# A change to a kernel

A Trainium2 kernel in Tile. Each change is traced through the code before it is run; then its result is given, and at the end why.

## The inputs

From the reference program:

~~~python
kernel_name = 'mk_flamingo_gated_d4_seqx_r4_1f1cdb'
~~~

The reference program's inputs, by name, type and shape:

~~~text
x: float32 [1, 2048, 256]
ctx_1024: float32 [1, 1601, 256]
mask_BxS2_if0: int32 [1, 1601]
mask_BxSxS2_bf0: bool [1, 2048, 1601]
mask_BxS2_bf0: bool [1, 1601]
g_xattn: float32 [4]
g_ffn: float32 [4]
L0_xattn_Wk: float32 [256, 256]
L0_xattn_bk: float32 [256]
L0_xattn_Wv: float32 [256, 256]
L0_xattn_bv: float32 [256]
L0_xattn_Wq: float32 [256, 256]
L0_xattn_bq: float32 [256]
L0_xattn_Woff: float32 [80, 256]
L0_xattn_boff: float32 [80]
L0_xattn_Wo: float32 [256, 256]
L0_xattn_bo: float32 [256]
L0_ffn_w1: float32 [1024, 256]
L0_ffn_conv_w: float32 [1024, 1, 3]
L0_ffn_conv_b: float32 [1024]
L0_ffn_w2: float32 [256, 1024]
L1_xattn_Wq: float32 [256, 256]
L1_xattn_bq: float32 [256]
L1_xattn_Wk: float32 [256, 256]
L1_xattn_bk: float32 [256]
L1_xattn_Wv: float32 [256, 256]
L1_xattn_bv: float32 [256]
L1_xattn_Wo: float32 [256, 256]
L1_xattn_bo: float32 [256]
L1_ffn_w_gate: float32 [1024, 256]
L1_ffn_w_up: float32 [1024, 256]
L1_ffn_w_down: float32 [256, 1024]
L2_xattn_Wq: float32 [256, 256]
L2_xattn_Wk: float32 [256, 256]
L2_xattn_Wv: float32 [256, 256]
L2_xattn_Wo: float32 [256, 256]
L2_ffn_shared_w1: float32 [1024, 256]
L2_ffn_shared_b1: float32 [1024]
L2_ffn_shared_w2: float32 [256, 1024]
L2_ffn_shared_b2: float32 [256]
L2_ffn_router_w: float32 [8, 256]
L2_ffn_router_b: float32 [8]
L2_ffn_spec_w1: float32 [8, 1024, 256]
L2_ffn_spec_b1: float32 [8, 1024]
L2_ffn_spec_w2: float32 [8, 256, 1024]
L2_ffn_spec_b2: float32 [8, 256]
L3_xattn_Wq: float32 [256, 256]
L3_xattn_Wkv: float32 [256, 512]
L3_xattn_Wout: float32 [256, 256]
L3_xattn_bout: float32 [256]
L3_ffn_router_w: float32 [8, 256]
L3_ffn_w1: float32 [8, 1024, 256]
L3_ffn_b1: float32 [8, 1024]
L3_ffn_w2: float32 [8, 256, 1024]
L3_ffn_b2: float32 [8, 256]
~~~

## The kernel

This version passes the check below. Parts that the changes do not touch are left out, as marked.

~~~python
from contextlib import ExitStack
import concourse.bass as bass
import concourse.tile as tile
from concourse import mybir
from concourse.masks import make_causal_mask, make_identity
from concourse._compat import with_exitstack
F32 = mybir.dt.float32
F32R = mybir.dt.float32r
F16 = mybir.dt.float16
BF16 = mybir.dt.bfloat16
I32 = mybir.dt.int32
U32 = mybir.dt.uint32
U8 = mybir.dt.uint8
AF = mybir.ActivationFunctionType
ALU = mybir.AluOpType
AX = mybir.AxisListType
P = 128
S = 2048
S2 = 1601
D = 256
H = 16
HD = 16
NK = 5
HK = H * NK
FF = 1024
NE = 8
NC = S // P
EPS = 1e-5
NEG = -1e30
MAGIC = 12582912.0
VW = 17
VT = 4 * VW + 16
SW = (S2 + 3) // 4
TROWS = S2 + 3
K2 = S2 + 7
NCK = (S2 + P - 1) // P
AUX, AUXB, PADROW = 0, 4, 8
NTB = 13
WROW = 8 * FF
NT = (2 * S + NE * (P - 1)) // P
XS = 256.0
PB = 8
PAIRS = {1: 0, 2: 0, 3: 0}
BLOCKS = (256, 512, 512, 512, 256)
ORDER = [(1, 0), (1, 1), (2, 0), (1, 2), (2, 1), (1, 3), (2, 2), (1, 4), (2, 3), (2, 4)]
CONVS = {(1, 0, 0): [0], (1, 1, 0): [1], (2, 0, 0): [2], (2, 1, 0): [3], (2, 2, 0): [4]}
EARLY = 2
@with_exitstack
def flamingo_kernel(ctx: ExitStack, tc: tile.TileContext, a: dict, out: bass.AP):
    nc = tc.nc
    const = ctx.enter_context(tc.tile_pool(name="const", bufs=1))
    res = ctx.enter_context(tc.tile_pool(name="res", bufs=1))
    sm = ctx.enter_context(tc.tile_pool(name="sm", bufs=2))
    dram = ctx.enter_context(tc.tile_pool(name="dram", bufs=1, space=bass.MemoryType.DRAM))
    banks = {}
    def psum_phase(scope, **tags):
        banks["pool"] = scope.enter_context(
            tc.tile_pool(name="psum", bufs=1, space=bass.MemoryType.PSUM)
        )
        banks["tags"] = tags
    def ps_one(name, tag="ms"):
        return banks["pool"].tile([P, 512], F32, tag=tag, name=name, bufs=banks["tags"][tag])
    def row(pool, ap, n, name, tag=None):
        t = pool.tile([P, n], ap.dtype, tag=tag or name, name=name)
        nc.sync.dma_start(t, ap.partition_broadcast(P))
        return t
    def load(pool, ap, name, tag=None, bufs=None):
        t = pool.tile(list(ap.shape), ap.dtype, tag=tag or name, name=name, bufs=bufs)
        nc.sync.dma_start(t, ap)
        return t
    class Tokens:
        turn = 0
        def renew(self):
            self.turn += 1
            self.tiles = [
                res.tile([P, 4, D], F32, tag=f"x{b}", name=f"x{b}_{self.turn}") for b in range(4)
            ]
        def block(self, b):
            return self.tiles[b]
        def load(self, b, src):
            nc.sync.dma_start(
                self.tiles[b],
                src[4 * b * P : 4 * (b + 1) * P, :].rearrange("(c p) d -> p c d", p=P),
            )
        def __call__(self, c):
            return self.tiles[c // 4][:, c % 4, :]
    x = Tokens()
    x.renew()
    ident = const.tile([P, P], F32, tag="ident", name="ident")
    make_identity(nc, ident)
    ident_b = const.tile([P, P], BF16, tag="ident_b", name="ident_b")
    nc.vector.tensor_copy(ident_b, ident)
    ident_h = const.tile([P, P], F16, tag="ident_h", name="ident_h")
    nc.vector.tensor_copy(ident_h, ident)
    cmask = const.tile([P, P], BF16, tag="cmask", name="cmask")
    make_causal_mask(nc, cmask, mask_val=NEG)
    cmaskT = const.tile([P, P], BF16, tag="cmaskT", name="cmaskT")
    nc.gpsimd.memset(cmaskT, 0.0)
    nc.gpsimd.affine_select(
        out=cmaskT, in_=cmaskT, compare_op=ALU.is_ge, fill=NEG, base=0,
        pattern=[[1, P]], channel_multiplier=-1,
    )
    before_b = const.tile([P, P], BF16, tag="before_b", name="before_b")
    nc.gpsimd.memset(before_b, 1.0)
    nc.gpsimd.affine_select(
        out=before_b, in_=before_b, compare_op=ALU.is_gt, fill=0.0, base=0,
        pattern=[[1, P]], channel_multiplier=-1,
    )
    ones_b = const.tile([P, P], BF16, tag="ones_b", name="ones_b")
    nc.gpsimd.memset(ones_b, 1.0)
    gates = const.tile([P, 8], F32, tag="gates", name="gates")
    nc.sync.dma_start(gates[:, 0:4], a["g_xattn"].partition_broadcast(P))
    nc.sync.dma_start(gates[:, 4:8], a["g_ffn"].partition_broadcast(P))
    nc.scalar.activation(gates, gates, AF.Tanh)
    def gate_x(i):
        return gates[:, i : i + 1]
    def gate_f(i):
        return gates[:, 4 + i : 5 + i]
    def add_gated(pool, c, o, gate, bias=None):
        nc.vector.scalar_tensor_tensor(x(c), o, gate, x(c), ALU.mult, ALU.add)
        if bias is not None:
            nc.vector.tensor_tensor(x(c), x(c), bias, ALU.add)
    def gated_row(pool, ap, gate, name):
        t = row(pool, ap, D, name)
        nc.vector.tensor_scalar(t, t, gate, None, ALU.mult)
        return t
    def rsqrt(out_, v, n, name):
        y = sm.tile([P, n], F32, tag=f"rsy{n}", name=f"rsy_{name}")
        t = sm.tile([P, n], F32, tag=f"rst{n}", name=f"rst_{name}")
        yi = y.bitcast(I32)
        nc.vector.tensor_scalar(yi, v.bitcast(I32), 1, None, ALU.logical_shift_right)
        nc.vector.tensor_scalar(yi, yi, -1.0, float(0x5F3759DF), ALU.mult, ALU.add)
        for k in range(3):
            nc.vector.scalar_tensor_tensor(t, y, -0.5, y, ALU.mult, ALU.mult)
            nc.vector.tensor_tensor(t, t, v, ALU.mult)
            nc.vector.scalar_tensor_tensor(
                out_ if k == 2 else y, t, 1.5, y, ALU.add, ALU.mult
            )
    def normed(pool, c0, n, name, tag="xn", out_=None, scale=None):
        mv = sm.tile([P, n, 2], F32, tag=f"mv{n}", name=f"mv_{name}")
        for i in range(n):
            st = sm.tile([P, 6], F32, tag="bnst", name=f"bnst_{name}_{i}")
            nc.vector.bn_stats(st, x(c0 + i))
            nc.vector.bn_aggr(mv[:, i, :], st)
        v = sm.tile([P, n], F32, tag=f"va{n}", name=f"va_{name}")
        rstd = sm.tile([P, n], F32, tag=f"rstd{n}", name=f"rstd_{name}")
        nc.vector.tensor_scalar(v, mv[:, :, 1], EPS, None, ALU.add)
        rsqrt(rstd, v, n, name)
        if scale is not None:
            nc.vector.tensor_scalar(rstd, rstd, scale, None, ALU.mult)
        xn = pool.tile([P, n, D], F32, tag=tag, name=f"xn_{name}", bufs=1) if out_ is None else out_
        for i in range(n):
            nc.vector.tensor_scalar(
                xn[:, i, :], x(c0 + i), mv[:, i, 0:1], rstd[:, i : i + 1],
                ALU.subtract, ALU.mult,
            )
        return xn
    def turned(xT, xn, n, name, tag="ms"):
        for dd in range(2):
            pt = ps_one(f"lnT_{name}_{dd}", tag)
            for i in range(n):
                nc.tensor.transpose(
                    pt[:, i * P : (i + 1) * P], xn[:, i, dd * P : (dd + 1) * P], ident
                )
            nc.scalar.copy(xT[:, dd, : n * P], pt[:, : n * P])
    def quantised(outs, ins, pool, name, width):
        n = len(ins)
        am = sm.tile([P, n, 2], F32, tag=f"am{n}", name=f"am_{name}")
# ... lines 169 to 180 left out
    def ternary(out_, w, name, ones):
        ws = const.tile([P, 2], F32, tag=f"ws_{name}", name=f"ws_{name}")
# ... lines 183 to 196 left out
    kd = {
        li: dram.tile([H, 64, K2 + (S if li == 3 else 0)], F32, tag=f"kd{li}", name=f"kd{li}")
        for li in (1, 2, 3)
    }
    md = dram.tile([S, K2], BF16, tag="md", name="md")
    vd = {
        li: dram.tile(
            [4, P, NCK + (NC if li == 3 else 0), VT], F32, tag=f"vd{li}", name=f"vd{li}"
        )
        for li in (1, 2, 3)
# ... lines 207 to 211 left out
    def aux_rows(pool):
        t = pool.tile([P, 8], F32, tag="auxc", name="auxc")
        ti = pool.tile([P, 2], I32, tag="auxi", name="auxi")
# ... lines 215 to 227 left out
    def keys(pool, li, w, bias, src, s0, n_all, at, last=0, tag="st"):
        for ee in range(2):
            hi = pool.tile([P, n_all + last], F32R, tag="khi", name=f"khi{li}_{ee}_{at}", bufs=1)
            lo = pool.tile([P, n_all + last], F32R, tag="klo", name=f"klo{li}_{ee}_{at}", bufs=1)
# ... lines 232 to 260 left out
    def value_tiles(pool, n=3):
        ts = []
        for i in range(n):
            t = pool.tile([P, 4, VT], F32, tag=f"vt{i}", name=f"vt{i}")
            nc.vector.memset(t, 0.0)
            nc.vector.memset(
                t[:, :, 0 : 4 * VW].rearrange("p g (j e) -> p g j e", e=VW)[:, :, :, HD], 1.0
            )
            ts.append(t)
        return ts
    def values(ts, li, w, bias, src, s0, n_all, ci0, tag="st"):
        for i in range((n_all + P - 1) // P):
            kp = min(P, n_all - i * P)
# ... lines 274 to 289 left out
    table = dram.tile([H * TROWS, 64], F32, tag="table", name="table")
    def table_setup(pool):
        return (
            load(pool, a["L0_wk"], "wk0", tag="wk"), row(pool, a["L0_bk"], D, "bk0"),
            load(pool, a["L0_wv"], "wv0", tag="wv"), row(pool, a["L0_bv"], D, "bv0"),
        )
    def gather_table(pool, cT, w):
        wk, bk, wv, bv = w
        tab3 = table.rearrange("(h r) e -> r h e", h=H)
        zero = pool.tile([2, H, 32], F32, tag="zero", name="zero")
# ... lines 300 to 304 left out
        for kc in range(NCK):
            k0 = kc * P
            kp = min(P, S2 - k0)
            kv = pool.tile([P, H, 32], F32, tag="kv", name=f"kv_{kc}", bufs=6)
            pt = ps_one(f"pkv_{kc}", "st")
            for i, (w, bias) in enumerate(((wk, bk), (wv, bv))):
                for dd in range(2):
# ... lines 312 to 324 left out
    def sampled_setup(pool):
# ... lines 326 to 334 left out
        mi = pool.tile([P, S2], I32, tag="mi", name="mi")
# ... lines 336 to 338 left out
        ln = pool.tile([P, 4], F32, tag="ln", name="ln")
        L, rL, nL, nan = (ln[:, i : i + 1] for i in range(4))
# ... lines 341 to 346 left out
        def counted(n, pattern, base, cm, name):
            ti = pool.tile([P, n], I32, tag="ti", name=f"{name}_i")
            view = ti if len(pattern) == 1 else ti.rearrange("p (h k) -> p h k", k=NK)
            nc.gpsimd.iota(view, pattern=pattern, base=base, channel_multiplier=cm)
            t = pool.tile([P, n], F32, tag=name, name=name)
            nc.vector.tensor_copy(t, ti)
            return t
# ... lines 354 to 359 left out
    NU = 4
    hu, ku = H // NU, HK // NU
    NI = D + 3 * HK
    items = dram.tile([NC, P, NI], F32, tag="items", name="items")
    def sampled_in(pool, w, c, it=None):
        xn = normed(pool, c, 1, f"s{c}", tag="xn0")
        xT = pool.tile([P, 2, P], F32, tag="xT0", name=f"xT0_{c}")
# ... lines 367 to 372 left out
        qT = pool.tile([P, 2, P], F32, tag="qT0", name=f"qT0_{c}")
# ... lines 374 to 390 left out
        if not kept:
            it = pool.tile([P, NI], F32, tag="it0", name=f"it0_{c}", bufs=2)
# ... lines 393 to 402 left out
        off = pool.tile([P, HK], F32, tag="off", name=f"off_{c}")
        nc.vector.tensor_tensor(off, po[:, :HK], w["boff"], ALU.add)
        nc.vector.tensor_scalar(off, off, w["tok"][:, c : c + 1], None, ALU.add)
        whole = pool.tile([P, HK], I32, tag="whole", name=f"whole_{c}")
        f0 = pool.tile([P, HK], F32, tag="f0", name=f"f0_{c}")
        f1 = pool.tile([P, HK], F32, tag="f1", name=f"f1_{c}")
# ... lines 409 to 430 left out
    def item_tile(s2, c):
        return s2.tile([P, NI], F32, tag="it", name=f"it_{c}", bufs=2)
    def sampled_rows(s2, c, it=None):
# ... lines 434 to 438 left out
        for u in range(NU):
            g = s2.tile([P, ku, 64], F32, tag="g", name=f"g_{c}_{u}", bufs=NU + 1)
# ... lines 441 to 450 left out
    def sampled_out(s2, w, c, it, gs):
        q4 = it[:, 0:D]
        ww = it[:, D : D + 2 * HK].rearrange("p (k n) -> p k n", n=2)
        sc = s2.tile([P, HK, 2], F32, tag="sc", bufs=1, name=f"sc_{c}")
        n10 = 2 * NK
        for u in range(NU):
            pr = s2.tile([P, hu, n10, HD], F32, tag="pr", bufs=1, name=f"pr_{c}_{u}")
# ... lines 458 to 467 left out
        s1 = sm.tile([P, H, NK], F32, tag="s1", name=f"s1_{c}", bufs=2)
# ... lines 469 to 471 left out
        mx = sm.tile([P, H], F32, tag="scm", name=f"scm_{c}", bufs=2)
        mxb = mx.unsqueeze(2).to_broadcast([P, H, NK])
        nc.vector.tensor_reduce(mx, s1, AX.X, ALU.max)
        nc.vector.tensor_tensor(s1, s1, mxb, ALU.subtract)
        nc.scalar.activation(s1, s1, AF.Exp)
        nc.vector.tensor_reduce(mx, s1, AX.X, ALU.add)
        nc.vector.reciprocal(mx, mx)
        nc.vector.tensor_tensor(s1, s1, mxb, ALU.mult)
        nc.vector.tensor_tensor(
# ... lines 481 to 483 left out
        cx = s2.tile([P, H, HD], F32, tag="cx", bufs=5, name=f"cx_{c}")
        wf = ww.rearrange("p k n -> p (k n)")
        for u in range(NU):
            pr = s2.tile([P, hu, n10, HD], F32, tag="pr", bufs=1, name=f"pv_{c}_{u}")
# ... lines 488 to 497 left out
    def sampled_add(pool, w, c):
# ... lines 499 to 504 left out
        cxT = pool.tile([P, 2, P], F32, tag="cxT", bufs=1, name=f"cxTs_{c}")
# ... lines 506 to 512 left out
    def conv_setup(f0, pool, ones):
        w = {"xs": {}}
        for n, dt in (("w1", F16), ("w2", BF16)):
            raw = load(pool, a[f"L0_{n}"], f"L0{n}", tag="fw", bufs=1)
            w[n] = f0.tile(list(raw.shape), dt, tag=f"L0{n}q", name=f"L0{n}q")
            w["s" + n] = ternary(w[n], raw, f"l0{n}", ones)
        w["cw"] = load(f0, a["conv_w"], "cw")
        w["cb"] = load(f0, a["conv_b"], "cb")
        nc.vector.tensor_scalar(w["cw"], w["cw"], w["sw1"], 1.0 / XS, ALU.mult, ALU.mult)
        w["g2"] = const.tile([P, 1], F32, tag="g2c", name="g2c")
        nc.vector.tensor_tensor(w["g2"], w["sw2"], gate_f(0), ALU.mult)
        return w
    def block_of(c):
        return next((t0, n) for t0, n in blocks if t0 <= c * P < t0 + n)
    def strip(fp, w, c):
        t0, n = block_of(c)
        if t0 not in w["xs"]:
            t = fp.tile([P, 4, 514], F16, tag="xs", name=f"xs_{t0}", bufs=2)
            w["xs"][t0] = t
            if t0 == 0:
                nc.vector.memset(t[:, :, 0:1], 0.0)
            if t0 + n == S:
                nc.vector.memset(t[:, :, n + 1 : n + 2], 0.0)
        return w["xs"][t0], c * P - t0 + 1
    def conv_in(fp, w, c):
        xn = normed(fp, c, 1, f"c{c}")[:, 0, :]
        am = sm.tile([P, 2], F32, tag="amc", name=f"amc_{c}")
# ... lines 540 to 546 left out
        xh = fp.tile([P, 2, D], F16, tag="xh16", name=f"xh16_{c}")
# ... lines 548 to 558 left out
        t0, n = block_of(c)
        if c * P == t0 and c > 0:
            t, at = strip(fp, w, c - 1)
            nc.scalar.copy(t[:, :, at + P : at + P + 1], p4[:, :, 0:1])
        if (c + 1) * P == t0 + n and c < NC - 1:
            t, at = strip(fp, w, c + 1)
            nc.scalar.copy(t[:, :, at - 1 : at], p4[:, :, P - 1 : P])
    def conv_chunk(fp, w, c):
        xs, at = strip(None, w, c)
        hT = fp.tile([P, 8, P], F32, tag="hTc", name=f"hTc_{c}")
# ... lines 569 to 591 left out
        h = fp.tile([P, FF], F32, tag="fh", name=f"ch_{c}")
# ... lines 593 to 598 left out
        q = fp.tile([P, FF], BF16, tag="fq", name=f"chq_{c}")
# ... lines 600 to 602 left out
    def down(fp, c, q, w2, coef, name):
        hT = fp.tile([P, 8, P], BF16, tag="fhT", name=f"{name}hT_{c}")
# ... lines 605 to 616 left out
    def gated_setup(f0, pool, ones):
        w, s = {}, {}
        for n in ("wg", "wu", "wd"):
            raw = load(pool, a[f"L1_{n}"], f"L1{n}", tag="fw", bufs=1)
            w[n] = f0.tile(list(raw.shape), BF16, tag=f"L1{n}q", name=f"L1{n}q")
            s[n] = ternary(w[n], raw, f"l1{n}", ones)
        k = const.tile([P, 2], F32, tag="l1k", name="l1k")
# ... lines 624 to 629 left out
    def gated_chunk(fp, w, c):
        xn = normed(fp, c, 1, f"g{c}")
        q = fp.tile([P, D], BF16, tag="xqb", bufs=1, name=f"gqb_{c}")
# ... lines 633 to 639 left out
        xT = fp.tile([P, 2, P], BF16, tag="xTg", bufs=1, name=f"xTg_{c}")
        nc.scalar.copy(xT.rearrange("p d n -> p (d n)"), pt[:, :D])
        h = fp.tile([P, FF], F32, tag="fh", name=f"gh_{c}")
        for nh in range(2):
            hs = slice(nh * 512, nh * 512 + 512)
            r = fp.tile([P, 512], F32, tag="gr", name=f"gr_{c}_{nh}")
# ... lines 646 to 656 left out
        t = sm.tile([P, 4], F32, tag="gt", name=f"gt_{c}")
# ... lines 658 to 666 left out
        q = fp.tile([P, FF], BF16, tag="fq", name=f"ghq_{c}")
# ... lines 668 to 670 left out
    xnd = dram.tile([S, D], F32, tag="xnd", name="xnd")
    xd = dram.tile([S, D], F32, tag="xd", name="xd")
    xbuf = dram.tile([NT * P, D], F32, tag="xbuf", name="xbuf")
    ybuf = dram.tile([NT * P, D], F32, tag="ybuf", name="ybuf")
    hot = [const.tile([P, NC, NE], F32, tag=f"hot{k}", name=f"hot{k}") for k in range(2)]
    wk = const.tile([P, NC, 2], F32, tag="wk", name="wk")
    pos = const.tile([P, 2, NC], I32, tag="pos", name="pos")
    tbs = const.tile([P, 2 * NE + 1, NTB], F32, tag="tbs", name="tbs")
    slot = {2: 0, 3: NE + 1}
    def expert_of(li, e):
        kind, i = ("s", ...) if e == NE else ("e", e)
        return [a[f"L{li}_{kind}{w}"][i] for w in ("w1", "w2", "b1")]
    def clear_rows(pool):
        z = pool.tile([P, D], F32, tag="zrow", name="zrow")
        nc.vector.memset(z, 0.0)
        for t in range(NT):
            nc.sync.dma_start(xbuf[t * P : (t + 1) * P, :], z)
    def expert_scales(pool, tag, n, bufs):
        n_e = 2 * NE + 1
        work = pool.tile([P, hu * 2 * NK * HD], F32, tag="pr", name="scwork", bufs=1)
        used = [0]
        def part(k):
            used[0] += k
            return work[:, used[0] - k : used[0]]
        m4 = part(4 * n_e).rearrange("p (i k) -> p i k", k=2)
        for li, e in [(2, e) for e in range(NE + 1)] + [(3, e) for e in range(NE)]:
# ... lines 697 to 699 left out
            for i, w in enumerate((w1, w2)):
                w = w.rearrange("p c n -> p (c n)")
                for k in range(2):
                    r = pool.tile([P, n], F32, tag=tag, name=f"sc{s}_{i}_{k}", bufs=bufs)
# ... lines 704 to 708 left out
        def rest():
# ... lines 710 to 719 left out
            nc.tensor.transpose(pt[0:n3, 0:P], mf, ident)
            mx = part(P)[0:n3]
            nc.vector.tensor_reduce(mx[:, 0:1], pt[0:n3, 0:P], AX.X, ALU.max)
            dg = part(n3)[0:n3]
            nc.vector.tensor_scalar(dg, ident[0:n3, 0:n3], mx[:, 0:1], None, ALU.mult)
            nc.vector.memset(mx, 1.0)
            nc.tensor.matmul(pt[:, P : P + n3], mx, dg, start=True, stop=True)
            nc.vector.tensor_copy(mf, pt[:, P : P + n3])
            nc.vector.scalar_tensor_tensor(m[:, 2, :], m[:, 0, :], 256.0, m[:, 2, :], ALU.mult, ALU.add)
# ... lines 729 to 744 left out
    def router_setup(pool, li):
        w = {"li": li, "nb": NE + 1 if li == 2 else NE, "eps": 0.0 if li == 2 else 1e-8}
        w["rw"] = load(pool, a[f"L{li}_rw"], f"L{li}rw")
        w["rb"] = row(pool, a["L2_rb"], NE, "L2rb") if li == 2 else None
        w["rank"] = pool.tile([P, NE], F32, tag="rank", name=f"L{li}rank")
        ranki = pool.tile([P, NE], I32, tag="ranki", name=f"L{li}ranki")
        nc.gpsimd.iota(ranki, pattern=[[-1, NE]], base=NE, channel_multiplier=0)
        nc.vector.tensor_copy(w["rank"], ranki)
        return w
    def route(pool, w, c0, n, tags, ps):
        li, nb = w["li"], w["nb"]
        L = f"L{li}r{c0}"
        bs = slice(c0, c0 + n)
        r = sm.tile([P, 4, NE], F32, tag="rr", name=f"{L}r", bufs=1)[:, :n, :]
        for i in range(n):
# ... lines 760 to 767 left out
            xT = pool.tile([P, 2, P], F32, tag=tags[0], name=f"{L}xT_{i}", bufs=1)
# ... lines 769 to 780 left out
        m = sm.tile([P, 4, 3], F32, tag="rm", name=f"{L}m", bufs=1)[:, :n, :]
        def wide(i):
            return m[:, :, i : i + 1].to_broadcast([P, n, NE])
# ... lines 784 to 808 left out
        cb = sm.tile([P, 4, NE + 1], F32, tag="rc", name=f"{L}c", bufs=1)[:, :n, :]
# ... lines 810 to 817 left out
        b2 = pool.tile([nb, D], F32, tag=tags[1], name=f"{L}b2", bufs=1)
# ... lines 819 to 821 left out
        for i in range(n):
# ... lines 823 to 825 left out
            ct = pool.tile([nb, P], F32, tag=tags[2], name=f"{L}ct_{i}", bufs=1)
# ... lines 827 to 834 left out
    def positions(li, t):
        L = f"L{li}"
        used = [0]
        def part(*shape):
            n = 1
            for d in shape:
                n *= d
            v = t[:, used[0] : used[0] + n]
            used[0] += n
            assert used[0] <= 1024
            return v.rearrange("p (a b) -> p a b", a=shape[0]) if len(shape) == 2 else v
# ... lines 846 to 848 left out
        i8 = sm.tile([P, NE], I32, tag="i8", name=f"{L}i8", bufs=1)
        cnt = sm.tile([P, NC, NE], BF16, tag="cnt", name=f"{L}cnt", bufs=1)
        nc.vector.tensor_tensor(cnt, hot[0], hot[1], ALU.add)
        pc = ps_one(f"{L}pc", "ac")
        cf = cnt.rearrange("p c e -> p (c e)")
        nc.tensor.matmul(pc[:, 0:n1], before_b, cf, start=True, stop=True)
# ... lines 855 to 882 left out
        ti = sm.tile([1, NT], I32, tag="ti", name=f"{L}ti", bufs=1)
# ... lines 884 to 894 left out
    def rows_of(c, k):
        return bass.IndirectOffsetOnAxis(ap=pos[:, k, c : c + 1].bitcast(U32), axis=0)
    def split_weights(li, e, dst):
        s = slot[li] + e
        for i, w in enumerate(expert_of(li, e)[:2]):
            w = w.rearrange("p c n -> p (c n)")
            d = dst[i].rearrange("p (a n) -> p a n", a=2)
            for k in range(2):
# ... lines 903 to 905 left out
                r = res.tile([P, FF], F32, tag=f"x{j}", name=f"raw{li}_{e}_{i}_{k}")
# ... lines 907 to 912 left out
    def hidden(pool, nm, w1, tb, xr):
        w1 = w1.rearrange("p (a d f) -> p a d f", a=2, d=2)
        xh = pool.tile([P, 2, 2, P], F16, tag="xh", name=f"xh{nm}", bufs=2)
# ... lines 916 to 921 left out
        hh = pool.tile([P, 2, 8, P], F16, tag="hh", name=f"hh{nm}", bufs=2)
        for f0 in range(0, 8, 4):
            ph = ps_one(f"eh{nm}_{f0}", "mx").rearrange("p (f n) -> p f n", n=P)
            h = pool.tile([P, 4, P], F32, tag="eh", name=f"h{nm}_{f0}", bufs=2)
            for f in range(4):
# ... lines 927 to 943 left out
    def second(nm, w2, hh):
        w2 = w2.rearrange("p (a k d) -> p a k d", a=2, k=8)
        py = ps_one(f"ey{nm}", "st")
        for k in range(8):
            for u, (ah, aw) in enumerate(((0, 0), (0, 1), (1, 0))):
                nc.tensor.matmul(
                    py[:, :D], hh[:, ah, k, :], w2[:, aw, k, :],
                    start=k == 0 and u == 0, stop=k == 7 and u == 2,
                )
        return py[:, :D]
    def moe(li):
        L, shared = f"L{li}", li == 2
        with ExitStack() as st:
            psum_phase(st, mx=3, st=2, ac=1, ms=2)
            m0 = st.enter_context(tc.tile_pool(name=f"{L}m", bufs=1))
            w8 = m0.tile([P, NE, WROW], F16, tag="w8", name=f"{L}w8")
            half = WROW // 2
            def pair(nm):
                return [
                    m0.tile([P, half], F16, tag=f"wt{i}", name=f"{L}w{i}{nm}", bufs=2)
                    for i in range(2)
                ]
            def in_turn(items):
                last = None
                for begin in items + [None]:
                    then = begin() if begin is not None else None
                    if last is not None:
                        last()
                    last = then
            ti = positions(li, res.tile([P, FF], F32, tag="x3", name=f"{L}work"))
# ... lines 974 to 993 left out
            def shared_chunk(c):
# ... lines 995 to 1000 left out
                xr = m0.tile([P, D], F32, tag="xr", name=f"{L}xr_s{c}", bufs=2)
                nc.scalar.dma_start(xr, xnd[rows, :])
                xo = m0.tile([P, D], F32, tag="xo", name=f"{L}xo_{c}", bufs=1)
                nc.scalar.dma_start(xo, xd[rows, :])
                hh = hidden(m0, f"{L}s{c}", ws[0], tbs[:, NE, :], xr)
                def then():
                    y = second(f"{L}s{c}", ws[1], hh)
                    yo = m0.tile([P, D], F32, tag="yo", name=f"{L}yo_s{c}", bufs=2)
                    nc.vector.tensor_scalar(
                        yo, y, tbs[:, NE, 10:11], gate_f(li), ALU.mult, ALU.mult
                    )
                    nc.vector.tensor_tensor(yo, yo, xo, ALU.add)
                    nc.scalar.dma_start(xd[rows, :], yo)
                return then
            def tile_of(t):
# ... lines 1016 to 1027 left out
                tb = m0.tile([P, NTB], F32, tag="tb", name=f"{L}tb_{t}", bufs=3)
# ... lines 1029 to 1031 left out
                xr = m0.tile([P, D], F32, tag="xr", name=f"{L}xr_{t}", bufs=2)
                nc.sync.dma_start(xr, xbuf[rows, :])
                hh = hidden(m0, f"{L}e{t}", wt[0], tb, xr)
                def then():
                    y = second(f"{L}e{t}", wt[1], hh)
                    yo = m0.tile([P, D], F32, tag="yo", name=f"{L}yo_{t}", bufs=2)
                    nc.vector.tensor_scalar(yo, y, tb[:, 10:11], None, ALU.mult)
                    nc.sync.dma_start(ybuf[rows, :], yo)
                return then
            in_turn(
                [lambda c=c: shared_chunk(c) for c in range(NC)]
                + [lambda t=t: tile_of(t) for t in range(NT)]
            )
    def combine(pool, tag, n, bufs, each=None):
# ... lines 1046 to 1048 left out
        for c in range(NC):
            for k in range(2):
                g = pool.tile([P, n], F32, tag=tag, name=f"yg_{c}_{k}", bufs=bufs)[:, :D]
# ... lines 1052 to 1059 left out
    def moe_out():
        with tc.tile_pool(name="fin", bufs=1) as fin:
            combine(
                fin, "yg", D, 12,
                lambda c: nc.sync.dma_start(out[c * P : (c + 1) * P, :], x(c)),
            )
    mpad_ = []
    for i in range(1):
        mpad_.append(const.tile([P, 4, P], BF16, tag=f"mpad{i}", name=f"mpad{i}"))
        nc.vector.memset(mpad_[i], 0.0)
    def padded_queries(pool, sets):
        qz = []
        for i in range(sets):
            qz.append([])
            for j in range(4):
                t = pool.tile([P, 512], F32R, tag=f"qz{i}{j}", name=f"qz{i}{j}", bufs=1)
                r = 64 * (1 - j % 2)
                nc.vector.memset(t[r : r + 64, :].bitcast(F32), 0.0)
                qz[i].append(t)
        return qz
    def attention_setup(ap_, li):
        mode = {1: "mask", 2: "ctx", 3: "both"}[li]
        w = {"li": li, "mode": mode, "kbufs": 6 if li == 3 else 4, "turn": [0],
             "pairs": PAIRS[li]}
        w["bo"] = gated_row(ap_, a[f"L{li}_bo"], gate_x(li), f"L{li}bo") if mode != "ctx" else None
        w["bq"] = load(ap_, a["L1_bq"], "L1bq") if mode == "mask" else None
        return w
    def query_scratch(name, n, rows):
        qd = dram.tile([H, 64, n], F32, tag=f"qd{name}", name=f"qd{name}")
        for ee in range(2):
            nc.sync.dma_start(qd[8 * ee : 8 * ee + 8, 32:48, :], rows[:, :n].bitcast(F32))
        return qd
    def queries(fp, w, t0, n, qd, tag):
        li = w["li"]
        wq = load(fp, a[f"L{li}_wq"], f"L{li}wq_{t0}", tag="wq", bufs=1)
        xT = fp.tile([P, 2, n], F32, tag="xTa", name=f"xTa{li}_{t0}", bufs=1)
# ... lines 1096 to 1106 left out
        for ee in range(2):
# ... lines 1108 to 1113 left out
            hi = fp.tile([P, n], F32R, tag="fq", name=f"qhi{li}_{t0}_{ee}", bufs=1)
            lo = fp.tile([P, n], F32R, tag="fhT", name=f"qlo{li}_{t0}_{ee}", bufs=1)
# ... lines 1116 to 1129 left out
    def mask_rows(pool):
        for i in range(NC):
            u = pool.tile([P, SW], I32, tag="mu", name=f"mu_{i}", bufs=2)
            nc.sync.dma_start(u, a["am"][i * P : (i + 1) * P, :])
            t = pool.tile([P, K2], BF16, tag="mqs", name=f"mqs_{i}", bufs=2)
            nc.vector.memset(t[:, S2:], NEG)
            nc.scalar.mul(t[:, :S2], u.bitcast(U8)[:, :S2], NEG)
            nc.sync.dma_start(md[i * P : (i + 1) * P, :], t)
    def block_masks(bp, t0, n):
        by_q = []
        for q0 in range(t0, t0 + n, P):
            t = bp.tile([P, K2], BF16, tag="mq", name=f"mq_{q0}", bufs=4)
            nc.sync.dma_start(t, md[q0 : q0 + P, :])
            by_q.append(t)
        return by_q
    def scored(bp, w, t0, n, g, qd, masks):
        li, mode = w["li"], w["mode"]
# ... lines 1147 to 1157 left out
        for t in range(2):
            h2 = slice(4 * g + 2 * t, 4 * g + 2 * t + 2)
            kt.append(bp.tile([P, kd[li].shape[2]], F32R, tag="kt", name=f"kt{nm}_{t}", bufs=w["kbufs"]))
# ... lines 1161 to 1168 left out
        v = bp.tile([P, vd[li].shape[2], VT], F32, tag="v", name=f"v{nm}")
        nc.scalar.dma_start(v[:, : len(chunks), :], vd[li][g, :, : len(chunks), :])
        npm = -(-nk // 512)
        part = sm.tile([P, ni, 2, 2, npm], F32, tag=f"part{li == 3}", name=f"part{nm}", bufs=2)
        nc.vector.memset(part, -3e38)
        for t, i in [(t, i) for t in range(2) for i in range(ni)]:
# ... lines 1175 to 1181 left out
            def scores(pi, hh):
                k0 = starts[pi]
                m0, m1 = max(k0, d0), min(k0 + wd, d0 + P)
                ps = ps_one(f"ps{nm}_{i}_{t}_{pi}_{hh}", "mx")
                nc.tensor.matmul(
                    ps[:, :wd], qz[2 * t + hh][:, i * P : (i + 1) * P],
# ... lines 1188 to 1196 left out
            for pi in range(0, 2 * pairs, 2):
                for hh in range(2):
                    b = scores(pi + 1, hh)
                    u = bp.tile([P, 512], F32, tag="mc", name=f"mc{nm}_{i}_{t}_{pi}_{hh}", bufs=2)[:, :wd]
# ... lines 1201 to 1205 left out
            for pi in range(2 * pairs, pieces):
                for hh in range(2):
# ... lines 1208 to 1213 left out
                    else:
                        nc.vector.tensor_reduce(o, ps, AX.X, ALU.max)
        pt = ps_one(f"nm{nm}", "mx")
        nc.vector.memset(pt[:, 0:1], 0.0)
        ng = sm.tile([P, ni * 4], F32, tag="ng", name=f"ng{nm}", bufs=2)
# ... lines 1219 to 1221 left out
        if mode == "mask":
            nc.vector.tensor_scalar(ng, ng, 1e29, None, ALU.min)
        mpad = mpad_[0]
        ng4 = ng.rearrange("p (i t h) -> p i t h", t=2, h=2)
        mp = mpad.rearrange("p i (h r) -> p i h r", r=64)[:, :ni, :, 32:40]
        mp = mp.rearrange("p i h (t k) -> p i t h k", k=4)
        for k in range(3):
            nc.vector.tensor_copy(mp[:, :, :, :, k], ng4)
            if k < 2:
                nc.vector.tensor_tensor(ng4, ng4, mp[:, :, :, :, k], ALU.subtract)
        for i in range(ni):
            nc.tensor.matmul(
                pt[:, i * P : (i + 1) * P], mpad[:, i, :], ident_b, start=True, stop=True
            )
        for j in range(4):
            r = slice(64 * (j % 2) + 32, 64 * (j % 2) + 48)
            if j % 2:
                nc.scalar.activation(qz[j][r, :n], pt[r, :n], AF.Identity, bias=w["pad"][r])
            else:
                nc.vector.tensor_scalar(qz[j][r, :n], pt[r, :n], w["pad"][r], None, ALU.add)
        todo = []
        for ci, (k0, kp) in enumerate(chunks):
            at = 0 if mode == "mask" or k0 < koff else k0 - koff - t0
            if at < n:
                todo.append((ci, k0, kp, max(0, at), mode != "mask" and k0 >= koff and at >= 0))
        return w, t0, n, g, masks, kt, v, qz, todo
    def weighed(bp, w, t0, n, g, masks, kt, v, qz, todo):
        mode, nm, ni = w["mode"], f"{w['li']}_{t0}_{g}", n // P
        acc = ps_one(f"acc{nm}", "ac")
        done = None
        def product():
            m, ci, kp, at, ps_ = done
            for j, p in enumerate(ps_):
                tc.keep_in_program_order(
                    nc.tensor.matmul(
                        acc[32 * j : 32 * j + 32, at:n], v[:kp, ci, j * VW : j * VW + 32],
                        p[:kp, at:n], start=m == 0, stop=m == len(todo) - 1,
                    )
                )
        for m, (ci, k0, kp, at, diagonal) in enumerate(todo):
            ps_ = []
            for j in range(4):
                if j == 3 and done is not None:
                    product()
                st = ps_one(f"st{nm}_{ci}_{j}", "st")
                nc.tensor.matmul(
                    st[:kp, at:n], kt[j // 2][:, k0 : k0 + kp], qz[j][:, at:n],
                    start=True, stop=not (diagonal or mode == "mask"),
                )
                if mode == "mask":
                    for i in range(ni):
                        nc.tensor.matmul(
                            st[:kp, i * P : (i + 1) * P], masks[i][:, k0 : k0 + kp], ident_b,
                            start=False, stop=i == ni - 1,
                        )
                elif diagonal:
                    nc.tensor.matmul(
                        st[:kp, at : at + P], ident_b[:kp, :kp], cmaskT[:kp, :],
                        start=False, stop=True,
                    )
                p = bp.tile([P, 512], F32, tag="p", name=f"p{nm}_{ci}_{j}", bufs=PB)
                nc.scalar.activation(p[:kp, at:n], st[:kp, at:n], AF.Exp)
                ps_.append(p)
            done = m, ci, kp, at, ps_
        product()
        raw = bp.tile([P, n], F32, tag="raw", name=f"raw{nm}", bufs=1)
        nc.scalar.copy(raw, acc[:, :n])
        return raw
    def settled(bp, w, t0, n, g, raw, o):
        nm, ni = f"{w['li']}_{t0}_{g}", n // P
        tr = ps_one(f"tr{nm}", "st")
        for i in range(ni):
            nc.tensor.transpose(tr[:, i * P : (i + 1) * P], raw[:, i * P : (i + 1) * P], ident)
        tr3 = tr[:, :n].rearrange("p (i e) -> p i e", e=32)
        rs = sm.tile([P, ni * 4], F32, tag="rs", name=f"rs{nm}")
        nc.vector.tensor_scalar(rs, tr3[:, :, HD], 1e-30, None, ALU.max)
        nc.vector.reciprocal(rs, rs)
        nc.vector.tensor_tensor(
            o[:, :, g * 64 : g * 64 + 64].rearrange("p i (j d) -> p i j d", d=HD),
            tr3[:, :, 0:HD].rearrange("p (i j) d -> p i j d", j=4),
            rs.rearrange("p (i j) -> p i j", j=4).unsqueeze(3).to_broadcast([P, ni, 4, HD]),
            ALU.mult,
        )
    def project(bp, w, t0, n, o):
        li = w["li"]
        wo = load(bp, a[f"L{li}_wo"], f"L{li}wo_{t0}", tag="wo", bufs=1)
        for i in range(n // P):
            c = t0 // P + i
            pt = ps_one(f"oT{li}_{c}", "ms")
            for dd in range(2):
                nc.tensor.transpose(
                    pt[:, dd * P : (dd + 1) * P], o[:, i, dd * P : (dd + 1) * P], ident
                )
            oT = bp.tile([P, 2, P], F32, tag="oT", name=f"oTs{li}_{c}", bufs=1)
            nc.scalar.copy(oT.rearrange("p c n -> p (c n)"), pt[:, :D])
            po = ps_one(f"po{li}_{c}", "ms")
            for dd in range(2):
                nc.tensor.matmul(
                    po[:, :D], oT[:, dd, :], wo[:, dd, :], start=dd == 0, stop=dd == 1
                )
            add_gated(bp, c, po[:, :D], gate_x(li), w["bo"])
    def attend(bp, units, finish):
        before = None
        for unit in units + [None]:
            now = None
            if unit is not None:
                now = scored(bp, *unit())
            if before is not None:
                finish(before, weighed(bp, *before))
            before = now
    def first_part():
        with ExitStack() as st:
            psum_phase(st, mx=3, st=3, ac=1, ms=1)
            s0 = st.enter_context(tc.tile_pool(name="s0", bufs=1))
            s2 = st.enter_context(tc.tile_pool(name="s2", bufs=2))
            f0 = st.enter_context(tc.tile_pool(name="f0", bufs=1))
            ap_ = st.enter_context(tc.tile_pool(name="ap", bufs=1))
            with tc.tile_pool(name="pro", bufs=1) as pro, ExitStack() as pro_rest:
                cT = pro.tile([P, 2, S2], F32, tag="cT", name="cT")
                ctx_src = a["ctxT"].rearrange("(c p) k -> p c k", p=P)
                nc.sync.dma_start(cT[:, :, :512], ctx_src[:, :, :512])
                tw = table_setup(pro)
                nc.sync.dma_start(cT[:, :, 512:], ctx_src[:, :, 512:])
                x.load(3, a["x"])
                sw = sampled_setup(pro)
                pro_rest.enter_context(tc.issue_after(gather_table(pro, cT, tw)))
                for b in (2, 1, 0):
                    x.load(b, a["x"])
                sw["wo"] = load(s0, a["L0_wo"], "wo0")
                sw["bo"] = gated_row(s0, a["L0_bo"], gate_x(0), "bo0")
                for c in range(NC - 1, NC - 1 - EARLY, -1):
                    it = item_tile(s2, c)
                    sampled_in(pro, sw, c, it)
                    sampled_out(s2, sw, c, *sampled_rows(s2, c, it))
                for c in range(NC - 1 - EARLY, -1, -1):
                    sampled_in(pro, sw, c)
                one, pad = aux_rows(const)
                nopad = const.tile([P, 1], F32, tag="nopad", name="nopad")
                nc.vector.memset(nopad, 0.0)
                aux = pro.tile([P, K2], F32R, tag="aux", name="aux")
                kpr = row(pro, a["kpm"], SW, "kpr").bitcast(U8)
                npad = const.tile([P, 1], F32, tag="npad", name="npad")
                nc.vector.tensor_scalar(npad, pad, NEG, None, ALU.mult)
                ones = pro.tile([P, P], F32, tag="ones", name="ones")
                nc.vector.memset(ones, 1.0)
                cw = conv_setup(f0, pro, ones)
                mask_rows(pro)
                ws = {}
                vts = value_tiles(pro)
                for li in (1, 2, 3):
                    if li == 1:
                        nc.vector.tensor_scalar(
                            aux[:, :S2], kpr[:, :S2], npad, one, ALU.mult, ALU.add
                        )
                        nc.vector.tensor_scalar(
                            aux[:, S2:], kpr[:, S2 - 1 : S2].to_broadcast([P, K2 - S2]),
                            npad, one, ALU.mult, ALU.add,
                        )
                    elif li == 2:
                        nc.vector.tensor_scalar(
                            aux, aux.bitcast(F32), 0.0, one, ALU.mult, ALU.add
                        )
                    for ee in range(2):
                        nc.sync.dma_start(
                            kd[li][8 * ee : 8 * ee + 8, 32:48, 0:K2], aux.bitcast(F32)
                        )
                    if li == 3:
                        for n0 in range(0, S, 512):
                            for ee in range(2):
                                nc.sync.dma_start(
                                    kd[li][8 * ee : 8 * ee + 8, 32:48, K2 + n0 : K2 + n0 + 512],
                                    aux[:, :512].bitcast(F32),
                                )
                    wk = load(pro, a[f"L{li}_wk"], f"L{li}wk", tag="wk")
                    wv = load(pro, a[f"L{li}_wv"], f"L{li}wv", tag="wv")
                    nc.vector.tensor_scalar(wk, wk, 0.25, None, ALU.mult)
                    kb = vb = None
                    if li == 1:
                        kb = load(pro, a["L1_bk"], "L1bk")
                        nc.vector.tensor_scalar(kb, kb, 0.25, None, ALU.mult)
                        vb = row(pro, a["L1_bv"], D, "L1bv")
                    keys(pro, li, wk, kb, cT, 0, S2, 0, K2 - S2)
                    values(vts, li, wv, vb, cT, 0, S2, 0)
                    if li < 3:
                        ws[li] = attention_setup(ap_, li)
                gw = gated_setup(f0, pro, ones)
                zr = pro.tile([P, 512], F32R, tag="zr", name="zr")
                pr_ = pro.tile([P, 512], F32R, tag="prw", name="prw")
                nc.vector.memset(zr.bitcast(F32), 0.0)
                nc.vector.tensor_scalar(pr_, zr.bitcast(F32), pad, None, ALU.add)
                qds = {
                    (li, i): query_scratch(f"{li}_{i}", 512, pr_ if li == 1 else zr)
                    for li in (1, 2) for i in range(2)
                }
                clear_rows(pro)
            bp = st.enter_context(tc.tile_pool(name="bp", bufs=2))
            fp = st.enter_context(tc.tile_pool(name="fp", bufs=1))
            ws[1]["qz"] = ws[2]["qz"] = padded_queries(bp, 2)
            ws[2]["turn"] = ws[1]["turn"]
            ws[1]["pad"], ws[2]["pad"] = pad, nopad
            rt = router_setup(ap_, 2)
            for c in range(NC - 1 - EARLY, -1, -1):
                sampled_out(s2, sw, c, *sampled_rows(s2, c))
            scales = expert_scales(s2, "g", ku * 64, NU + 1)
            outs = {}
            def begin(li, bi):
                queries(fp, ws[li], *blocks[bi], qds[li, bi % 2], "ms")
            def conv(bi):
                t0, n = blocks[bi]
                c0, c1 = t0 // P, (t0 + n) // P
                for c in range(c1 - 1 if c1 == NC else c1 - 2, c0 - 2, -1):
                    if c >= 0:
                        sampled_add(fp, sw, c)
                        conv_in(fp, cw, c)
                    if c + 1 < c1:
                        conv_chunk(fp, cw, c + 1)
                begin(1, bi)
            masks = {}
            def unit(li, bi, g):
                t0, n = blocks[bi]
                for b in CONVS.get((li, bi, g), ()):
                    conv(b)
                if g == 0 and li == 1:
                    masks[bi] = block_masks(bp, t0, n)
                return ws[li], t0, n, g, qds[li, bi % 2], masks[bi]
            def finish(u, raw):
                w, t0, n, g = u[:4]
                li, bi = w["li"], blocks.index((t0, n))
                if g == 0:
                    outs[li, bi] = bp.tile(
                        [P, n // P, D], F32, tag="o", name=f"o{li}_{t0}", bufs=1
                    )
                o = outs[li, bi]
                settled(bp, w, t0, n, g, raw, o)
                if g == 3:
                    project(bp, w, t0, n, o)
                    if (li, bi) == (2, 1):
                        scales()
                    if li == 2:
                        route(fp, rt, t0 // P, n // P, ("cxT", "gr", "wq"), "ms")
                    if li == 1:
                        for c in range(t0 // P, (t0 + n) // P):
                            gated_chunk(fp, gw, c)
                        begin(2, bi)
            attend(
                bp,
                [(lambda li=li, bi=bi, g=g: unit(li, bi, g)) for li, bi in ORDER for g in range(4)],
                finish,
            )
        return qds, nopad
    def third_attention(qds, nopad):
        with ExitStack() as st:
            psum_phase(st, mx=3, st=3, ac=1, ms=1)
            ap_ = st.enter_context(tc.tile_pool(name="ap3", bufs=1))
            bp = st.enter_context(tc.tile_pool(name="bp3", bufs=2))
            w = attention_setup(ap_, 3)
            rt = router_setup(ap_, 3)
            combine(bp, "p", 512, PB)
            w["qz"], w["pad"] = padded_queries(ap_, 3), nopad
            wk = load(ap_, a["L3_wk"], "L3wk_", tag="wk")
            wv = load(ap_, a["L3_wv"], "L3wv_", tag="wv")
            nc.vector.tensor_scalar(wk, wk, 0.25, None, ALU.mult)
            vts = value_tiles(ap_, 2)
            order = [(bi, t0, 512) for bi, t0 in enumerate(range(0, S, 512))]
            outs = {}
            def begin(bi, t0, n):
                tag = "ms" if bi else "st"
                xT = queries(bp, w, t0, n, qds[2, bi % 2], tag)
                keys(bp, 3, wk, None, xT, 0, n, K2 + t0, tag=tag)
                values(vts, 3, wv, None, xT, 0, n, NCK + t0 // P, tag=tag)
            def unit(bi, t0, n, g):
                if g == 0 and bi == 0:
                    begin(*order[0])
                if g == 1 and bi + 1 < len(order):
                    begin(*order[bi + 1])
                return w, t0, n, g, qds[2, bi % 2], None
            def finish(u, raw):
                _, t0, n, g = u[:4]
                if g == 0:
                    outs[t0] = bp.tile([P, n // P, D], F32, tag="o", name=f"o3_{t0}", bufs=1)
                settled(bp, *u[:4], raw, outs[t0])
                if g == 3:
                    project(bp, w, t0, n, outs[t0])
                    route(bp, rt, t0 // P, n // P, ("oT", "fq", "fhT"), "ms")
            attend(bp, [(lambda b=b, g=g: unit(*b, g)) for b in order for g in range(4)], finish)
    qds, nopad = first_part()
    moe(2)
    third_attention(qds, nopad)
    moe(3)
    moe_out()
def _layout(v):
    import numpy as np
    def con(t):
        return np.ascontiguousarray(t)
    def split(wT):
        return con(wT.reshape(wT.shape[0] // P, P, wT.shape[1]).transpose(1, 0, 2))
    def byp(t):
        return con(t.reshape(-1, P).T)
    def words(t):
        o = np.zeros((t.shape[0], -(-t.shape[1] // 4) * 4), bool)
        o[:, : t.shape[1]] = t
        return o.view(np.int32)
    o = {
        "x": con(v["x"][0]),
        "ctxT": con(v["ctx_1024"][0].T),
        "mask": con(v["mask_BxS2_if0"][0]),
        "am": words(v["mask_BxSxS2_bf0"][0]),
        "kpm": words(v["mask_BxS2_bf0"])[0],
        "g_xattn": v["g_xattn"],
        "g_ffn": v["g_ffn"],
    }
    for w in ("k", "v", "q", "o"):
        o[f"L0_w{w}"] = split(v[f"L0_xattn_W{w}"].T)
        o[f"L0_b{w}"] = v[f"L0_xattn_b{w}"]
    o["L0_bqp"] = byp(v["L0_xattn_bq"])
    o["L0_woff"] = split(v["L0_xattn_Woff"].T)
    o["L0_boff"] = v["L0_xattn_boff"]
    o["L0_w1"] = split(v["L0_ffn_w1"].T)
    o["L0_w2"] = split(v["L0_ffn_w2"].T)
    o["conv_w"] = con(v["L0_ffn_conv_w"].reshape(-1, P, 3).transpose(1, 0, 2))
    o["conv_b"] = byp(v["L0_ffn_conv_b"])
    o["L1_wg"] = split(v["L1_ffn_w_gate"].T)
    o["L1_wu"] = split(v["L1_ffn_w_up"].T)
    o["L1_wd"] = split(v["L1_ffn_w_down"].T)
    kv = v["L3_xattn_Wkv"]
    proj = {
        1: [v[f"L1_xattn_W{w}"].T for w in "qkvo"],
        2: [v[f"L2_xattn_W{w}"].T for w in "qkvo"],
        3: [v["L3_xattn_Wq"], kv[:, :D], kv[:, D:], v["L3_xattn_Wout"]],
    }
    for i, (q, k, vv, w) in proj.items():
        o[f"L{i}_wq"] = split(q)
        o[f"L{i}_wk"] = split(k)
        o[f"L{i}_wv"] = split(vv)
        o[f"L{i}_wo"] = split(w)
    o["L1_bq"] = byp(v["L1_xattn_bq"])
    o["L1_bk"] = byp(v["L1_xattn_bk"])
    o["L1_bv"] = v["L1_xattn_bv"]
    o["L1_bo"] = v["L1_xattn_bo"]
    o["L3_bo"] = v["L3_xattn_bout"]
    def experts(i, kind, w1, b1, w2, b2):
        def each(f, t):
            return f(t) if kind == "s" else np.stack([f(u) for u in t])
        o[f"L{i}_{kind}w1"] = each(lambda t: split(t.T), w1)
        o[f"L{i}_{kind}w2"] = each(lambda t: split(t.T), w2)
        o[f"L{i}_{kind}b1"] = each(byp, b1)
        o[f"L{i}_{kind}b2"] = b2
    f = {n[7:]: t for n, t in v.items() if n.startswith("L2_ffn_")}
    experts(2, "s", f["shared_w1"], f["shared_b1"], f["shared_w2"], f["shared_b2"])
    experts(2, "e", f["spec_w1"], f["spec_b1"], f["spec_w2"], f["spec_b2"])
    o["L2_rw"] = split(f["router_w"].T)
    o["L2_rb"] = f["router_b"]
    f = {n[7:]: t for n, t in v.items() if n.startswith("L3_ffn_")}
    experts(3, "e", f["w1"], f["b1"], f["w2"], f["b2"])
    o["L3_rw"] = split(f["router_w"].T)
    return {n: con(t) for n, t in o.items()}
def _program(arrays):
    import concourse.bacc as bacc
    nc = bacc.Bacc("TRN2", target_bir_lowering=False, num_devices=1)
    aps = {
        n: nc.dram_tensor(f"in_{n}_dram", t.shape, mybir.dt.from_np(t.dtype), kind="ExternalInput").ap()
        for n, t in arrays.items()
    }
    out = nc.dram_tensor("out_0_dram", (S, D), F32, kind="ExternalOutput").ap()
    with tile.TileContext(nc, schedule_with_timeline_sim=True) as tc:
        flamingo_kernel(tc, aps, out)
    return nc
def kernel(**inputs):
    import numpy as np
    from concourse.bass_utils import run_bass_kernel_spmd
    arrays = _layout({n: np.asarray(t) for n, t in inputs.items()})
    nc = _program(arrays)
    r = run_bass_kernel_spmd(nc, [{f"in_{n}_dram": t for n, t in arrays.items()}], core_ids=[0])
    return r.results[0]["out_0_dram"].reshape(1, S, D)
~~~

## The check

Each version is built for the chip and then run in the instruction-level simulator with its race detector on. The run must end, and the outputs must be finite and agree with the reference within bounds. A version can fail by a data race, a semaphore race, a deadlock, NaN or inf, wrong values, a read of memory that it has not written, or a refusal by the build. The simulator fills memory that was never written with NaN and refuses most reads of bytes that still belong to an earlier tile. Tile gives a tile its slot at its first write; tiles of one tag take their slots in the order in which the code first writes them, while other ready work may be reordered; a deadlock over slots is found when the kernel is built.

## Change 1, to the kernel above

~~~diff
--- before.py
+++ after.py
@@ -42,8 +42,8 @@
 PB = 8
 PAIRS = {1: 0, 2: 0, 3: 0}
 BLOCKS = (256, 512, 512, 512, 256)
-ORDER = [(1, 0), (1, 1), (2, 0), (1, 2), (2, 1), (1, 3), (2, 2), (1, 4), (2, 3), (2, 4)]
-CONVS = {(1, 0, 0): [0], (1, 1, 0): [1], (2, 0, 0): [2], (2, 1, 0): [3], (2, 2, 0): [4]}
+ORDER = [(1, 0), (2, 0), (1, 1), (1, 2), (2, 1), (1, 3), (2, 2), (1, 4), (2, 3), (2, 4)]
+CONVS = {(1, 0, 0): [0], (2, 0, 0): [1], (1, 1, 1): [2], (2, 1, 0): [3], (2, 2, 0): [4]}
 EARLY = 2
 @with_exitstack
 def flamingo_kernel(ctx: ExitStack, tc: tile.TileContext, a: dict, out: bass.AP):
~~~

### Trace

1. The hunk changes two tables.
 - `ORDER` moves `(2, 0)` ahead of `(1, 1)`. The units of block 0 of layer 2 now run straight after those of block 0 of layer 1.
 - `CONVS` moves conv 1 from `(1, 1, 0)` to `(2, 0, 0)`, and conv 2 from `(2, 0, 0)` to `(1, 1, 1)`.
 - Touched through them: the DRAM scratches `qds[li, bi % 2]`, tags `mq`, `xs`, `o`, the `qz` sets, and the order in which `x` is updated. No shape, pool or bank count changes.

2. Unit sequence by hand. `attend` takes `for unit in units + [None]`, first `now = scored(bp, *unit())`, then `finish(before, weighed(bp, *before))`. So the finish of one unit is traced after the scoring of the next.
 - Trip 0: `(1,0,0)`: conv 0, `begin(1, 0)`, masks[0], scored. Nothing to finish.
 - Trip 3: `(1,0,3)` scored; `(1,0,2)` finished.
 - Trip 4, old: `(1,1,0)` scored, then `(1,0,3)` finished.
 - Trip 4, new: `(2,0,0)` scored, then `(1,0,3)` finished.
 - Trip 8, new: `(1,1,0)` scored, then `(2,0,3)` finished.
 - Last trip: `None`, then `(2,4,3)` finished; unchanged.

3. Conv order. Do the convs still precede their users? Conv 1 runs at trip 4, as before, and ends in `begin(1, bi)` with bi = 1, writing `qds[1, 1]`, which `(1,1,0)` reads at trip 8. Conv 2 runs inside `unit` at `(1,1,1)`, trip 9, and calls `begin(1, 2)`, which writes `qds[1, 0]`. The last reader of its earlier contents was `(1,0,3)` at trip 3, and the next is `(1,2,0)` at trip 12. The convs still run 0, 1, 2, 3, 4, so the two `xs` slots are requested in the same order. This closes on those trip numbers.

4. Masks. `if g == 0 and li == 1: masks[bi] = block_masks(...)`. At trip 4 `(2,0,0)` returns `masks[0]`, set at trip 0, so no KeyError. Layer 2 has mode "ctx", and `weighed` uses `masks` only under `mode == "mask"`. The `mq` tiles of block 1 come at trip 8, after the finish of `(1,0,3)` at trip 4. No slot cycle here.

5. Query scratch of layer 2. Who writes `qds[2, 0]` before trip 4 scores from it? The writers are:
 - `query_scratch`: `nc.sync.dma_start(qd[8 * ee : 8 * ee + 8, 32:48, :], ...)`, rows 32 to 47 of every head only;
 - `queries`, called by `begin(2, bi)`: `queries(fp, ws[li], *blocks[bi], qds[li, bi % 2], "ms")`.
 `begin(2, 0)` is called in one place: `finish` with `li == 1` and `g == 3`, that is, the finish of `(1,0,3)`. Under the new order it is traced in trip 4 after `scored` for `(2,0,0)`.
 In the old order trip 4 scored `(1,1,0)` and `(2,0,0)` came at trip 8, four trips after `begin(2, 0)`. The table needed that spacing.

6. Could the dependency tracker wait for the later write? No: dependencies follow traced order, so the read in `scored` is ordered before the write in `begin(2, 0)` as a write-after-read. No race and no deadlock results; the read sees what was there before. Nor can another block have filled it: `(2, 2)` shares the buffer, but its `begin` comes much later. The tile is alone under tag `qd2_0` in a bufs=1 DRAM pool.

7. What is read? The loads in `scored` are partly left out, but it is handed `qds[2, 0]` and group 0, and `qz` is multiplied in `qz[2 * t + hh][:, i * P : (i + 1) * P]`. `padded_queries` zeroes only half of each tile's partitions, and the code writes rows 32 to 47 of the live half from `pt`. The other live rows must come from the scratch, whose query rows for heads 0 to 3 were never written, hence NaN. `qz` cannot hold good queries of this block from elsewhere, since they are not computed until `begin(2, 0)`.

8. Propagation. NaN enters the score matmuls, the maxima and `AF.Exp`, then `acc`. `settled` clamps the denominator with `ALU.max` 1e-30, yet the numerators `tr3[:, :, 0:HD]` stay NaN. Then `project` adds them to `x`. Groups 1 to 3 are scored from trip 5 on, after `begin(2, 0)`, and are sound.

9. Weighing. The fault is certain on every schedule: `(2,0,0)` reads query rows never written. No earlier tile owns the bytes, so a refusal for stale ownership is less likely than NaN spreading from the fill. The forecast is NaN on the way, with a report of an unwritten read as the nearest alternative.

Verdict before the run: it produces NaN or inf (chance of passing: 3 in 100).

### Result

The version produced NaN or inf.

~~~text
NonfiniteError: qd2_0_2581 has 12288 nan elements, 75%
~~~

## Trying a fix

Step 5 found it. For one head of `qd2_0`, 64 rows by the 256 columns of block 0 make 16384 elements; `query_scratch` fills 16 rows, so 48 × 256 = 12288, 75%, are NaN. A repair must trace `begin(2, 0)` before that scoring; draining in `attend` keeps the new `ORDER`.

~~~diff
--- before.py
+++ after.py
@@ -1321,10 +1321,14 @@
                 )
             add_gated(bp, c, po[:, :D], gate_x(li), w["bo"])
-    def attend(bp, units, finish):
+    def attend(bp, units, finish, drain=()):
         before = None
-        for unit in units + [None]:
+        for k, unit in enumerate(units + [None]):
             now = None
             if unit is not None:
-                now = scored(bp, *unit())
+                args = unit()
+                if k in drain and before is not None:
+                    finish(before, weighed(bp, *before))
+                    before = None
+                now = scored(bp, *args)
             if before is not None:
                 finish(before, weighed(bp, *before))
@@ -1468,4 +1472,5 @@
                 [(lambda li=li, bi=bi, g=g: unit(li, bi, g)) for li, bi in ORDER for g in range(4)],
                 finish,
+                [4 * k for k in range(1, len(ORDER)) if ORDER[k][0] == 2 and ORDER[k - 1] == (1, ORDER[k][1])],
             )
         return qds, nopad
~~~

The drain list is [4]. At trip 4 conv 1 is traced, then the finish of `(1,0,3)` with `begin(2, 0)`, then the scoring of `(2,0,0)`, which now reads written queries. No tile is added. The remaining risk is the new neighbours `(1, 1)` and `(1, 2)`: four `mq` slots must pass on before `(1,2,0)` is scored. The old `(1, 0)`, `(1, 1)` pair already waited that way, so a pass is likely. Chance of passing: 86 in 100.

The patched version passed the check.

The pass confirms that tracing `begin(2, 0)` before `(2,0,0)` is scored removes the fault; the patched version was not run on a chip. The patch cures it and keeps both changed tables. It gives up the one-unit look-ahead at trip 4 only. That the message counts one head's 64 rows was inferred, since the load in `scored` is left out. `third_attention` needs no drain: its `begin` runs in `unit`.

## Why change 1 failed

The rule comes from the code: a layer 2 unit must be scored after the finish of the same block's last layer 1 unit, because that finish writes its queries. Before the change, the four units of `(1, 1)` between `(1, 0)` and `(2, 0)` gave that spacing; one unit between them would have been enough. A chip would be harmed too: the traced order makes the program use whatever those DRAM rows held as queries (not run).

The trace in hindsight. Steps 5 to 7 decided it, and they hold. Step 7 inferred the load from the zeroed half of `qz`, since those lines of `scored` are left out; the share of NaN in the message now supports it. The result settles the doubt in step 9: the report is NaN in the scratch itself, so the path through `AF.Exp` and `project` in step 8 was not needed. The pass of the patched version, which keeps the new tables, shows that this check finds no other fault left with them; a fault that the drain also removed would not show.

To carry over. When the order of units in a software-pipelined loop changes, check that the step which produces a unit's input is traced before that unit is scored, because here the next unit is scored before the previous one is finished.
